# A change to a kernel

A Trainium2 kernel in raw Bass. Each change is traced through the code before it is run; then its result is given, and at the end why.

## The inputs

From the reference program:

~~~python
kernel_name = 'mk_vit_tower_cls_d1_tok_img768_r4_6a9a7d'
~~~

The reference program's inputs, by name, type and shape:

~~~text
x: float32 [32, 3, 84, 84]
cls_tok: float32 [1, 1, 192]
L0_tok_W: float32 [192, 3, 16, 16]
L0_tok_b: float32 [192]
L0_attn_W_attn: float32 [192, 576]
L0_attn_b_attn: float32 [576]
L0_attn_W_proj: float32 [192, 192]
L0_attn_b_proj: float32 [192]
L0_ffn_norm1_w: float32 [192]
L0_ffn_w_qkv: float32 [192, 1152]
L0_ffn_w_out: float32 [768, 192]
L0_ffn_norm2_w: float32 [192]
L0_ffn_w_router: float32 [192, 16]
L0_ffn_w_gate_up: float32 [16, 192, 768]
L0_ffn_w_down: float32 [16, 384, 192]
~~~

## The kernel

This version passes the check below. Parts that the changes do not touch are left out, as marked.

~~~python
from contextlib import ExitStack
import numpy as np
import concourse.bass as bass
from concourse import mybir
F32 = mybir.dt.float32
I32 = mybir.dt.int32
U32 = mybir.dt.uint32
ALU = mybir.AluOpType
ACT = mybir.ActivationFunctionType
AX = mybir.AxisListType
IMAGES, CH, SIDE, PATCH = 32, 3, 84, 16
GRID = SIDE // PATCH
S = GRID * GRID + 1
D = 192
C = 96
PK = CH * PATCH * PATCH // 128
IPT = 4
TILES = IMAGES // IPT
GT = 2
GROUPS = TILES // GT
GI = GT * IPT
CT = GI * S
H1, HD1 = 12, 16
HC = C // HD1
G, R, HD2 = 3, 4, 64
# ... lines 26 to 29 left out
PADS = (32 - S) * IPT * TILES
# ... lines 31 to 47 left out
for _name, _w in (("pos", D), ("who", 128), ("eye", 128), ("neghalf", 2 * GT), ("number", TILES), ("spare", TABLE_TILES),
                  ("mask1", S), ("head_of_row", HC),
                  ("group_of_row", G), ("turn", 4 * S), ("before", 128), ("ones", 128),
# ... lines 51 to 56 left out
_F = {}
_n = 0
for _name, _w in (("bcls", D), ("wpatch", PK * D), ("wqkv1", 2 * 3 * D), ("wproj", 2 * D), ("small", 16),
                  ("bprow", D), ("wqk2", 2 * 5 * 2 * C), ("wv2", 2 * D), ("wout", 6 * D), ("wr", 2 * E),
                  ("w2row", D)):
    _F[_name] = (_n, _w)
    _n += _w
NFRONT = _n
# ... lines 65 to 68 left out
def build_tower(nc, xp, fw, cst, wgu, wdn, moe_in, slots, resid, parts, out):
    ctx = ExitStack()
    with ctx:
        def sb(name, shape, dt=F32):
            return ctx.enter_context(nc.sbuf_tensor(name, shape, dt))
        def sem(name):
            return ctx.enter_context(nc.semaphore(name))
        big = sb("experts", [128, GU0 + E * 3 * FF])
        front = sb("front", [128, NFRONT])
# ... lines 78 to 80 left out
        probs2 = sb("probs2", [104, GT * G * IPT * 32])
        by_key = sb("probs2_by_key", [128, G * GT * IPT * R * S])
        attended2 = sb("attended2", [128, (R + 2) * GT * 128])
# ... lines 84 to 97 left out
        ps = [ctx.enter_context(nc.psum_tensor(f"bank{i}", [128, 512], F32)) for i in range(8)]
        def const(name, rows=128):
            a, w = _C[name]
            return ct[0:rows, a:a + w]
        def fview(name, rows=128):
            a, w = _F[name]
            return front[0:rows, a:a + w]
        eye, mask1 = const("eye"), const("mask1")
        wpatch = fview("wpatch").rearrange("p (k n) -> p k n", k=PK)
        wqkv1 = fview("wqkv1", C).rearrange("p (c n) -> p c n", c=2)
        wproj = fview("wproj", C).rearrange("p (c n) -> p c n", c=2)
# ... lines 109 to 118 left out
        at = [arena0]
        def carve(n, rows=128):
# ... lines 121 to 123 left out
            return big[0:rows, a:a + n]
# ... lines 125 to 133 left out
        def stage_a(g, s, values):
# ... lines 135 to 140 left out
            w.q1_all = carve(2 * GT * 128).rearrange("p (c n) -> p c n", c=2)
            w.q1 = w.q1_all[0:C]
            w.k1 = carve(2 * CT, C).rearrange("p (c i k) -> p c i k", c=2, k=S)
            w.kbd_all = carve(2 * GI * HC * S).rearrange("p (c i h k) -> p c i h k", c=2, i=GI, h=HC)
            w.kbd = w.kbd_all[0:C]
            w.vbd = (carve(GI * D) if values is None else values[:, 0:GI * D])\
                .rearrange("p (t i g r d) -> p t i g r d", t=GT, i=IPT, g=G, r=4)
            w.scp = carve(NR * 32)
            w.s3 = w.scp.rearrange("p (h k) -> p h k", k=32)[:, :, 0:S]
            w.pT = carve(G * GT * 128)
            return w
        def stage_b(g, s, probs, keyed, attended):
            w = of_group(g, s)
            w.fTb = carve(2 * GT * 128, C)
            w.qr_all = carve(2 * R * CT).rearrange("p (e i r q) -> p e i r q", e=2, i=GI, r=R)
            w.qr = w.qr_all[0:C]
            w.tmp = carve(2 * 4 * CT, C).rearrange("p (b m e i q) -> p b m e i q", b=2, m=2, e=2, q=S)
            w.kr = carve(2 * CT, C).rearrange("p (e i k) -> p e i k", e=2, k=S)
            w.kbd2_all = carve(2 * GI * G * S).rearrange("p (e i g k) -> p e i g k", e=2, i=GI, g=G)
            w.kbd2 = w.kbd2_all[0:C]
            w.v2 = tokens()
# ... lines 162 to 171 stand in the diff
            if n in (2, 3):
                return attended2[:, (n - 2) * PK * 128:(n - 1) * PK * 128]
            return xt[:, n % 2, :]
        set0 = set1 = at[0]
        A = [stage_a(g, 0, None) for g in range(1, GROUPS)]
        set1 = at[0]
        A = [stage_a(0, 1, by_key[:, :])] + A
        B = [stage_b(g, 1, probs2[:, :], by_key[:, :], attended2[:, :]) for g in range(GROUPS - 1)]
        B += [stage_b(3, 0, None, front[:, _F["wpatch"][0]:_F["small"][0]], xt_flat)]
        assert at[0] <= set1
        at = [0]
        def over(n, rows=128):
            a = at[0]
            at[0] += n
            assert at[0] <= NFRONT
            return front[0:rows, a:a + n]
        xy = over(STEPS * D)
        at = [0]
        def under(n, rows=128):
            a = at[0]
            at[0] += n
            assert at[0] <= G * GT * IPT * R * S
            return by_key[0:rows, a:a + n]
# ... lines 195 to 199 left out
        at = [0]
# ... lines 201 to 217 left out
        at = [0]
        def wide(n, rows=128):
# ... lines 220 to 222 left out
            return xt_flat[0:rows, a:a + n]
# ... lines 224 to 241 left out
        pads_set, fill_set, filled = sem("pads_set"), sem("fill_set"), sem("filled")
# ... lines 243 to 250 left out
        zt_done, zt_ready = sem("zt_done"), sem("zt_ready")
        k_done, q_done, k_ready, q_ready = sem("k_done"), sem("q_done"), sem("k_ready"), sem("q_ready")
        v_done, v_a = sem("v_done"), sem("v_a")
        kbd_ready = sem("kbd_ready")
        s_done = [sem("s_done_a"), sem("s_done_b")]
        mask_a, mask_b = sem("mask_a"), sem("mask_b")
        max_ready = [sem("max_ready_a"), sem("max_ready_b")]
        sub_ready = [sem("sub_ready_a"), sem("sub_ready_b")]
        exp_ready = [sem("exp_ready_a"), sem("exp_ready_b")]
        sum_ready = [sem("sum_ready_a"), sem("sum_ready_b")]
        rc_ready = [sem("rc_ready_a"), sem("rc_ready_b")]
        pt_done, pt_ready = sem("pt_done"), sem("pt_ready")
        o_done, o_ready = sem("o_done"), sem("o_ready")
        ot_done, ot_ready = sem("ot_done"), sem("ot_ready")
        proj_done, h1_ready = sem("proj_done"), sem("h1_ready")
        sq_ready = sem("sq_ready")
        u_ready = [sem("u_ready_a"), sem("u_ready_b")]
        ut_done, ut_ready = sem("ut_done"), sem("ut_ready")
        v2_done, v2_ready = sem("v2_done"), sem("v2_ready")
        eo_done = sem("eo_done")
# ... lines 271 to 277 stand in the diff
        hsum_ready = sem("hsum_ready")
        tokens_out = [sem("tokens_out0"), sem("tokens_out1")]
        mt_done, mt_ready = sem("mt_done"), sem("mt_ready")
        lg_done, lg_ready = sem("lg_done"), sem("lg_ready")
        r_dve, gap_ready, eg_ready = sem("r_dve"), sem("gap_ready"), sem("eg_ready")
        ohs_ready, ranks_done, ranks_read = sem("ohs_ready"), sem("ranks_done"), sem("ranks_read")
        gates_set, idx_ready, eid_ready = sem("gates_set"), sem("idx_ready"), sem("eid_ready")
        scattered, res_out = sem("scattered"), sem("res_out")
        known_in = [sem(f"known_in{n}") for n in range(len(KNOWN))]
        extra_in = [sem(f"extra_in{n}") for n in range(LISTED)]
        entry_in = [known_in[n] for n, (a, b) in enumerate(KNOWN) for _ in range(a, b)] + extra_in
        gathered = sem("gathered")
        xtr_done, xT_ready = sem("xtr_done"), sem("xT_ready")
        gate_done, up_done, sg_ready, hT_ready = sem("gate_done"), sem("up_done"), sem("sg_ready"), sem("hT_ready")
        hh_ready, htr_done = sem("hh_ready"), sem("htr_done")
        y_done, y_ready = sem("y_done"), sem("y_ready")
        NF = FF // 128
        def parts_of(j):
            return NF * min(j, E) + max(j - E, 0)
        gate_banks, up_banks = [ps[n] for n in (0, 1, 3)], [ps[n] for n in (2, 4, 7)]
        zeros_out = sem("zeros_out")
        y_out, flat_in = sem("y_out"), sem("flat_in")
        piece_in = [sem(f"piece_in{n}") for n in range(PIECES)]
        piece_sum, piece_ready, stored = sem("piece_sum"), sem("piece_ready"), sem("stored")
        block = ctx.enter_context(nc.Block())
        def tiles_used(eng):
            return eng.value_load(ei[0:1, 3 * LISTED:3 * LISTED + 1], min_val=E, max_val=STEPS)
        def load_late(eng, n):
            a = (E - LATE + n) * 3 * D
            eng.dma_start(big[:, a:a + 3 * D], wdn[:, a:a + 3 * D]).then_inc(late_in[n], 16)
            a = (LATE - 1 - n) * 3 * FF
            eng.dma_start(big[:, GU0 + a:GU0 + a + 3 * FF], wgu[:, a:a + 3 * FF]).then_inc(late_in[n], 16)
        def spread_values(copy, w, images, done):
            for i in images:
                for r in range(4):
                    last = copy(w.vbd[32 * r:32 * r + 32, :, i, :, r, :],
# ... lines 314 to 319 stand in the diff
                for n in range(1, PHASES + 1):
                    turn = [(stage, g), (other, other_g)]
                    if stage == "B" and other == "A" and n == A_FIRST:
                        turn.reverse()
                    for what, group in turn:
                        phases[what][n - 1](group)
        def nothing(g):
            pass
        def piece(n):
            return slice(n * (FLAT // PIECES), (n + 1) * (FLAT // PIECES))
        def flat(rows):
            return rows.rearrange("a n -> (a n)").rearrange("(p m) -> p m", p=128)
        @block.sync
        def _(sp):
            def load_x(n):
                if n >= 4:
                    sp.wait_ge(patch_done, n - 1 if n >= 6 else n - 3)
                sp.dma_start(patches(n), xp[n]).then_inc(x_in[n % 4], 16)
            def load_front(name, last, done):
                a, b = _F[name][0], sum(_F[last])
                sp.dma_start(front[:, a:b], fw[:, a:b]).then_inc(done, 16)
            load_x(0)
            load_front("bcls", "wpatch", patch_w_in)
# ... lines 343 to 345 left out
            load_front("wqkv1", "small", attn_w_in)
            load_front("bprow", "bprow", bias_in)
            lo = (E // 2) * 3 * FF
            real_rows = moe_in[0:TOKENS, :].rearrange("(t i q) n -> i q t n", i=IPT, q=S)
            def tokens_to_dram(g):
                sp.wait_ge(u_ready[1], g * GT + GT)
                for i in range(IPT):
                    sp.dma_start(real_rows[i][:, g * GT:g * GT + GT, :],
                                 B[g].u[32 * i:32 * i + S, :, :]).then_inc(tokens_out[g % 2], 16)
            for g in range(GROUPS):
# ... lines 356 to 376 left out
            for g in range(1, GROUPS):
                tokens_to_dram(g)
            dst = resid.rearrange("(t i q) n -> i q t n", i=IPT, q=S)
            sp.wait_ge(hsum_ready, GROUPS)
            for i in range(IPT):
# ... lines 382 to 393 left out
            sp.wait_ge(res_out, 16 * IPT)
            sp.dma_start(flat_h, flat(resid)).then_inc(flat_in, 16)
            sp.wait_ge(hsum_ready, GROUPS)
            sp.wait_ge(lg_ready, GROUPS)
# ... lines 398 to 404 left out
            for n in range(PIECES):
                cols = piece(n)
                sp.dma_start(halves[0][:, cols], flat(parts[0:TOKENS, :])[:, cols]).then_inc(piece_in[n], 16)
            for n in range(0, PIECES, 2):
                sp.wait_ge(piece_ready, n + 1)
                sp.dma_start(flat(out)[:, piece(n)], halves[0][:, piece(n)]).then_inc(stored, 16)
            sp.wait_ge(stored, 16 * PIECES)
        @block.gpsimd
        def _(pool):
            pool.memset(zeros[:, :], 0.0).then_inc(fill_set, 1)
            pool.memset(empty[:, :, :], 0.0).then_inc(fill_set, 1)
            for g in range(2):
                pool.memset(A[g].vbd, 0.0).then_inc(pads_a, 1)
                pool.memset(A[g].scp.rearrange("p (h k) -> p h k", k=32)[:, :, S:32], 0.0).then_inc(pads_a, 1)
            pool.wait_ge(first_in, 16)
            pool.wait_ge(fill_set, 2)
            pool.tensor_copy(empty[:, :, 1].bitcast(I32), const("spare")).then_inc(fill_set, 1)
            pool.iota(empty[:, :, 2].bitcast(I32), [[1, TABLE_TILES]], base=TOPK * TOKENS,
                      channel_multiplier=TABLE_TILES).then_inc(fill_set, 1)
            for k in range(TOPK):
# ... lines 425 to 433 stand in the diff
                pool.tensor_tensor(rs[s][:, 0:cols], ve[s][:, 0:cols], const("neghalf")[:, 0:cols], ALU.pow)\
                    .then_inc(rs_ready[n], 1)
            def a1(g):
                w = A[g]
                rstd(g, 0)
            def a2(g):
                w = A[g]
                if g == 0:
                    pool.wait_ge(bias_in, 16)
                pool.wait_ge(z_ready[0], g + 1)
                pool.tensor_tensor(w.h, w.h, bprow.unsqueeze(1).to_broadcast([128, GT, D]), ALU.add).then_inc(hb_ready, 1)
            def a3(g):
# ... lines 446 to 465 stand in the diff
            def b1(g):
                w = B[g]
# ... lines 468 to 475 stand in the diff
                    pool.wait_ge(rope_mul, g * 5 + (n + 1))
                    to = w.kr if n == 0 else w.qr[:, :, :, n - 1, :]
                    pool.tensor_tensor(to, w.tmp[:, n % 2, :, 0], w.tmp[:, n % 2, :, 1], ALU.add).then_inc(rope_add, 1)
                    if n == 0 and g < 2:
                        pool.wait_ge(rope_add, g * 5 + 1)
                        for e in range(2):
                            last = pool.tensor_tensor(
                                w.kbd2[:, e], w.kr[:, e].unsqueeze(2).to_broadcast([C, GI, G, S]),
                                const("group_of_row", C).unsqueeze(1).unsqueeze(3).to_broadcast([C, GI, G, S]),
                                ALU.mult)
                        last.then_inc(kbd2_ready, 1)
            def b6(g):
                w = B[g]
                rstd(g, 3)
                pool.wait_ge(x2_ready, g * 2 + 2)
                pool.tensor_tensor(hsum[:, bass.ds(g * GT, GT), :], w.hB, w.zB, ALU.add).then_inc(hsum_ready, 1)
            def scatter(q, rows):
                pool.wait_ge(filled, 16)
                pool.wait_ge(fill_set, 4 + 2 * TOPK)
                pool.wait_ge(gates_set, TOPK * (q + 1))
                pool.wait_ge(idx_ready, q + 1)
                for n in rows:
# ... lines 498 to 504 stand in the diff
                phase(3)
            scatter(0, range(3))
            b6(2)
# ... lines 508 to 514 stand in the diff
            pool.wait_ge(tokens_out[1], 2 * 16 * IPT)
            pool.wait_ge(zeros_out, 16)
            def gather(j):
                pool.wait_ge(entry_in[j], 16)
                pool.indirect_dma_start(xy[:, j * D:j * D + D], None, moe_in,
                                        bass.IndirectOffsetOnAxis(entry[:, j * 3 + 1:j * 3 + 2].bitcast(I32), 0)
                                        ).then_inc(gathered, 16)
            def scatter_y(j):
                pool.wait_ge(y_ready, j + 1)
                pool.indirect_dma_start(parts, bass.IndirectOffsetOnAxis(entry[:, j * 3 + 2:j * 3 + 3].bitcast(I32), 0),
                                        xy[:, j * D:j * D + D], None).then_inc(y_out, 16)
            def gather_ahead(j):
                pool.wait_ge(gathered, j * 16)
                gather(j)
            gather(0)
            for j in range(1, AHEAD):
                gather_ahead(j)
            pool.wait_ge(eid_ready, 1)
            used = tiles_used(pool)
            for j in range(E):
                scatter_y(j)
# ... lines 536 to 547 left out
        def _(act):
# ... lines 549 to 552 left out
            for g in range(2):
                act.activation(A[g].q1_all[C:128].rearrange("p c (i q) -> p (c i) q", q=32),
                               eye[C:128, C:128].unsqueeze(1).to_broadcast([32, 2 * GI, 32]), ACT.Copy)
                act.activation(A[g].kbd_all[C:128].rearrange("p c i h k -> p (c i h) k"),
                               mask1[C:128].unsqueeze(1).to_broadcast([32, 2 * GI * HC, S]), ACT.Copy).then_inc(mask_a, 1)
            def mask_rows(w):
                act.activation(w.qr_all[C:C + S, 0].rearrange("p i r q -> p (i r) q"),
                               eye[C:C + S, C:C + S].unsqueeze(1).to_broadcast([S, GI * R, S]), ACT.Copy)
                act.activation(w.kbd2_all[C:C + S, 0].rearrange("p i g k -> p (i g) k"),
                               mask1[C:C + S].unsqueeze(1).to_broadcast([S, GI * G, S]), ACT.Copy).then_inc(mask_b, 1)
            def a2(g):
                w = A[g]
                act.wait_ge(zt_done, g + 1)
                act.activation(w.fTa, w.ps[1][0:C, :], ACT.Copy).then_inc(zt_ready, 1)
            def copy_values(w, images):
                spread_values(lambda to, src: act.activation(to, src, ACT.Copy), w, images, v_a)
            def a3(g):
# ... lines 570 to 573 left out
                for c in range(2):
                    act.activation(w.k1[:, c].rearrange("p i k -> p (i k)"), w.ps[2][0:C, CT * c:CT * c + CT],
                                   ACT.Identity, bias=small[:, 2 + c:3 + c]).then_inc(k_ready, 1)
                act.wait_ge(q_done, g + 1)
# ... lines 578 to 585 left out
            def a4(g):
# ... lines 587 to 589 left out
            def a5(g):
                w = A[g]
                act.wait_ge(pt_done, g * 2 + 1)
                act.activation(w.pT[:, 0:512], w.ps[3][:, :], ACT.Copy).then_inc(pt_ready, 1)
                act.wait_ge(pt_done, g * 2 + 2)
                act.activation(w.pT[:, 512:768], w.ps[0][:, 0:256], ACT.Copy).then_inc(pt_ready, 1)
# ... lines 596 to 599 left out
                    act.activation(w.fTa[:, 256 * c:256 * c + 256], w.ps[2][0:C, 256 * c:256 * c + 256], ACT.Identity,
                                   bias=small[:, 4 + c:5 + c]).then_inc(ot_ready, 1)
            def b1(g):
                w = B[g]
                act.wait_ge(ut_done, g + 1)
                for c in range(2):
                    act.activation(w.fTb[:, 256 * c:256 * c + 256], w.ps[0][0:C, 256 * c:256 * c + 256], ACT.Identity,
                                   scale=small[:, 6 + c:7 + c]).then_inc(ut_ready, 1)
                if g in (0, 3):
                    mask_rows(w)
            def b2(g):
                w = B[g]
                act.wait_ge(v2_done, g + 1)
                act.activation(w.v2.rearrange("p t n -> p (t n)"), w.ps[1][:, 0:GT * D], ACT.Copy).then_inc(v2_ready, 1)
            def b3(g):
                w = B[g]
                act.wait_ge(sub_ready[1], g + 1)
                act.activation(w.sc[0:104, :], w.sc[0:104, :], ACT.Exp, scale=HD2 ** -0.5).then_inc(exp_ready[1], 1)
                if g < 2:
                    copy_values(A[g + 2], (2, 3))
            def b4(g):
# ... lines 621 to 642 stand in the diff
                for t in range(GT):
                    act.wait_ge(x2_ready, g * 2 + (t + 1))
                    act.activation(w.u[:, t, :], w.zB[:, t, :], ACT.Square,
                                   accum_out=ms[:, t:t + 1]).then_inc(sq_ready, 1)
            def b7(g):
                w = B[g]
                act.wait_ge(mt_done, g + 1)
                act.activation(w.fTb, w.ps[1][0:C, :], ACT.Copy).then_inc(mt_ready, 1)
            def gate_exp(q):
                act.wait_ge(gap_ready, q + 1)
                act.activation(eg[:, :], gap[:, :], ACT.Exp).then_inc(eg_ready, 1)
            def copy_ranks(q):
                act.wait_ge(ranks_done, q + 1)
                act.activation(ranks[:, :], ps[5][:, RANKS:], ACT.Copy).then_inc(ranks_read, 1)
            def keys(g):
                w = B[g]
                act.wait_ge(rope_add, g * 5 + 1)
                for n in range(G):
                    last = act.activation(w.kbd2[:, :, :, n, :], w.kr, ACT.Identity,
                                          scale=const("group_of_row", C)[:, n:n + 1])
                last.then_inc(kbd2_ready, 1)
            stages([nothing, a2, a3, a4, a5, nothing, a7, nothing], [b1, b2, b3, b4, b5, b6, b7, nothing])
# ... lines 665 to 684 left out
            act.wait_ge(lg_ready, GROUPS)
            act.wait_ge(hsum_ready, GROUPS)
            act.wait_ge(tokens_out[0], 2 * 16 * IPT)
            act.wait_ge(tokens_out[1], 2 * 16 * IPT)
# ... lines 689 to 692 left out
            def copy_x(j):
                act.wait_ge(xtr_done, j + 1)
                act.activation(xT[:, 0:128], ps[6][:, 0:128], ACT.Copy)
                for half in range(2):
                    last = act.activation(xT[64 * half:64 * half + 64, 128 + 128 * half:256 + 128 * half],
                                          ps[6][0:64, 128:256], ACT.Copy)
# ... lines 699 to 706 left out
            def copy_h(j):
                act.wait_ge(htr_done, j - E + 1)
                act.activation(hT[j % 2], ps[4][:, 0:FF], ACT.Copy).then_inc(hT_ready, 1)
# ... lines 710 to 731 left out
        def _(dve):
# ... lines 733 to 752 left out
            def softmax(g, n, w, rows):
                s3 = w.s3
                banks = [w.ps[(1 if n == 0 else 0) + t][0:rows, 0:12 * S].rearrange("p (h k) -> p h k", h=12)
                         for t in range(GT)]
                for t in range(GT):
                    dve.wait_ge(s_done[n], g * GT + (t + 1))
                    dve.tensor_reduce(mx[w.s][0:rows, 12 * t:12 * t + 12], banks[t], AX.X, ALU.max)\
                       .then_inc(max_ready[n], 1)
                for t in range(GT):
                    dve.wait_ge(max_ready[n], g * GT + (t + 1))
                    last = dve.tensor_tensor(s3[:, 12 * t:12 * t + 12, :], banks[t],
                                             mx[w.s][0:rows, 12 * t:12 * t + 12].unsqueeze(2).to_broadcast([rows, 12, S]),
                                             ALU.subtract)
                last.then_inc(sub_ready[n], 1)
            def row_sums(g, n, w, rows):
                s3 = w.s3
                dve.wait_ge(exp_ready[n], g + 1)
                dve.tensor_reduce(sm[w.s][0:rows, :], s3, AX.X, ALU.add).then_inc(sum_ready[n], 1)
                dve.wait_ge(sum_ready[n], g + 1)
                dve.reciprocal(rc[w.s][0:rows, :], sm[w.s][0:rows, :]).then_inc(rc_ready[n], 1)
# ... lines 773 to 783 left out
            def a1(g):
# ... lines 785 to 791 left out
            def a3(g):
# ... lines 793 to 801 left out
            def a4(g):
# ... lines 803 to 809 left out
            def a6(g):
                w = A[g]
                dve.wait_ge(o_done, g + 1)
                dve.tensor_tensor(w.o1.rearrange("p t (h d) -> p (t h) d", h=H1),
                                  w.ps[1][:, 0:GT * D].rearrange("p (h d) -> p h d", d=HD1),
                                  rc[w.s][:, :].unsqueeze(2).to_broadcast([128, NR, HD1]), ALU.mult).then_inc(o_ready, 1)
            def a8(g):
# ... lines 817 to 824 left out
                if g >= 2:
                    dve.wait_ge(tokens_out[g % 2], 16 * IPT)
# ... lines 827 to 829 left out
            def b2(g):
                w = B[g]
                for n in range(5):
# ... lines 833 to 835 left out
                    eo = w.ps[(2, 3, 0)[n % 3]][0:C, 0:2 * CT].rearrange("p (e i q) -> p e i q", e=2, i=GI)
                    turn = const("turn", C).rearrange("p (m e q) -> p m e q", m=2, e=2)
                    for m in range(2):
                        last = dve.tensor_tensor(w.tmp[:, n % 2, m], eo,
                                                 turn[:, m].unsqueeze(2).to_broadcast([C, 2, GI, S]), ALU.mult)
                    last.then_inc(rope_mul, 1)
            def b3(g):
                softmax(g, 1, B[g], 104)
                weigh(g)
            def weigh(g):
                w = B[g]
                row_sums(g, 1, w, 104)
                dve.wait_ge(pads_set, 1 if B[g].s else 2)
                for t in range(GT):
                    last = dve.tensor_tensor(
                        w.p2[:, t, :, :, 0:S],
                        w.sc[0:104, t * 12 * S:(t + 1) * 12 * S].rearrange("p (i g k) -> p g i k", i=IPT, g=G),
                        rc[w.s][0:104, 12 * t:12 * t + 12].rearrange("p (i g) -> p g i", i=IPT).unsqueeze(3)
                        .to_broadcast([104, G, IPT, S]), ALU.mult)
                last.then_inc(p2_ready, 1)
            def b4(g):
                w = B[g]
# ... lines 858 to 872 stand in the diff
                    dve.wait_ge(wo_done, g * GT + (t + 1))
                    dve.tensor_tensor(w.zB[:, t, :], w.ps[(3, 0)[t]][:, 0:D], w.zB[:, t, :], ALU.add).then_inc(x2_ready, 1)
                dve.wait_ge(sq_ready, g * GT + GT)
                dve.tensor_scalar(ve[1][:, :], ms[:, :], 1.0 / D, RMS_EPS, ALU.mult, ALU.add).then_inc(ve_ready[3], 1)
                dve.wait_ge(rs_ready[3], g + 1)
                for t in range(GT):
                    dve.scalar_tensor_tensor(w.u[:, t, :], w.zB[:, t, :], rs[1][:, t:t + 1], w2row,
                                             ALU.mult, ALU.mult).then_inc(u_ready[1], 1)
            def b8(g):
                w = B[g]
                dve.wait_ge(lg_done, g + 1)
                dve.tensor_copy(lg[:, bass.ds(g * (GT * E), GT * E)], w.ps[2][:, 0:GT * E]).then_inc(lg_ready, 1)
            done = [0]
            def then(ins):
                done[0] += 1
                ins.then_inc(r_dve, 1)
                dve.wait_ge(r_dve, done[0])
            def choose(q):
                ts = range(RT * q, RT * q + RT)
                tiles = slice(RT * q, RT * q + RT)
# ... lines 893 to 907 left out
            def place(q):
                tiles = slice(RT * q, RT * q + RT)
# ... lines 910 to 929 left out
            stages([a1, nothing, a3, a4, a5, a6, nothing, a8], [nothing, b2, b3, b4, b5, b6, nothing, b8])
# ... lines 931 to 1005 left out
        def _(pe):
            mm = pe.matmul
# ... lines 1008 to 1017 left out
            def keep_busy(bank, count):
                for _ in range(count):
                    mm(bank[:, 0:96], eye, eye[:, 0:96], start=True, stop=True)
            def patch(g, t):
# ... lines 1022 to 1026 left out
                for k in range(PK):
                    last = mm(bank[:, D * t:D * t + D], patches(n)[:, 128 * k:128 * k + 128], wpatch[:, k, :],
                              start=(k == 0), stop=(k == PK - 1))
                last.then_inc(patch_done, 1)
            def a1(g):
# ... lines 1032 to 1034 left out
            def a2(g):
# ... lines 1036 to 1040 left out
            def a3(g):
# ... lines 1042 to 1045 left out
                for c in range(2):
                    for k in range(2):
                        last = mm(w.ps[2][0:C, CT * c:CT * c + CT], wqkv1[:, k, D + C * c:D + C * c + C], real(w.fTa, k),
                                  start=(k == 0), stop=(k == 1))
                last.then_inc(k_done, 1)
                for t in range(GT):
                    for k in range(2):
                        last = mm(w.ps[0][:, D * t:D * t + D], w.fTa[:, 256 * k + 128 * t:256 * k + 128 * t + 128],
                                  wqkv1[:, k, 2 * D:3 * D], start=(k == 0), stop=(k == 1))
# ... lines 1055 to 1057 left out
                for c in range(2):
                    for k in range(2):
                        last = mm(w.ps[3][0:C, 256 * c:256 * c + 256], wqkv1[:, k, C * c:C * c + C],
                                  w.fTa[:, 256 * k:256 * k + 256], start=(k == 0), stop=(k == 1))
                last.then_inc(q_done, 1)
            def a4(g):
# ... lines 1064 to 1069 left out
                for t in range(GT):
                    for i in range(IPT):
                        for c in range(2):
                            last = mm(w.ps[1 + t][32 * i:32 * i + 32, HC * S * c:HC * S * (c + 1)],
                                      w.q1_all[:, c, 128 * t + 32 * i:128 * t + 32 * i + 32],
                                      w.kbd_all[:, c, IPT * t + i].rearrange("p h k -> p (h k)"), start=True, stop=True,
                                      tile_position=(0, 32 * i))
                    last.then_inc(s_done[0], 1)
            def a5(g):
# ... lines 1079 to 1085 left out
                for n in range(G):
# ... lines 1087 to 1092 left out
            def a6(g):
                w = A[g]
                pe.wait_ge(pt_ready, g * 2 + 2)
                for t in range(GT):
                    for i in range(IPT):
                        for n in range(G):
                            a = 256 * n + 128 * t + 32 * i
                            last = mm(w.ps[1][32 * i:32 * i + 32, D * t + 64 * n:D * t + 64 * n + 64], w.pT[:, a:a + 32],
                                      w.vbd[:, t, i, n].rearrange("p r d -> p (r d)"), start=True, stop=True,
                                      tile_position=(0, 32 * i))
                last.then_inc(o_done, 1)
# ... lines 1104 to 1107 left out
            def a8(g):
                w = A[g]
                pe.wait_ge(ot_ready, g * 2 + 2)
                for t in range(GT):
                    for k in range(2):
                        last = mm(w.ps[3][:, D * t:D * t + D], w.fTa[:, 256 * k + 128 * t:256 * k + 128 * t + 128],
                                  wproj[:, k, :], start=(k == 0), stop=(k == 1))
# ... lines 1115 to 1120 left out
            def b2(g):
# ... lines 1122 to 1124 left out
                for t in range(GT):
                    for k in range(2):
                        last = mm(w.ps[1][:, D * t:D * t + D], w.fTb[:, 256 * k + 128 * t:256 * k + 128 * t + 128],
# ... lines 1128 to 1131 left out
                for n in range(5):
                    if n >= 3:
                        pe.wait_ge(rope_mul, g * 5 + (n - 2))
                    for e in range(2):
                        for k in range(2):
                            last = mm(w.ps[(2, 3, 0)[n % 3]][0:C, CT * e:CT * e + CT], wqk2[:, k, (n + 4) % 5, e, :],
                                      real(w.fTb, k), start=(k == 0), stop=(k == 1))
                    last.then_inc(eo_done, 1)
            def b3(g):
# ... lines 1141 to 1147 left out
                for t in range(GT):
                    for i in range(IPT):
                        for e in range(2):
                            last = mm(w.ps[t][0:104, G * S * i:G * S * (i + 1)],
                                      w.qr_all[0:(C + S, C)[e], e, IPT * t + i].rearrange("p r q -> p (r q)"),
                                      w.kbd2_all[0:(C + S, C)[e], e, IPT * t + i].rearrange("p g k -> p (g k)"),
                                      start=(e == 0), stop=(e == 1))
                    last.then_inc(s_done[1], 1)
            def b4(g):
                w = B[g]
                if g == 0:
                    for t in range(GT):
                        patch(3, t)
                else:
                    keep_busy(w.ps[3], (0, 14, 4, 0)[g])
                pe.wait_ge(p2_ready, g + 1)
                for n in range(G):
                    for t in range(GT):
                        a = (n % 2) * GT * 104 + 104 * t
                        last = pe.transpose(w.ps[(2, 2, 3)[n]][:, a:a + 104], w.p2[:, t, n].rearrange("p i k -> p (i k)"),
                                            eye[0:104, 0:104])
                    if n:
# ... lines 1170 to 1196 stand in the diff
                w = B[g]
                keep_busy(w.ps[1], (7, 7, 0, 8)[g])
                turned(w.ps[1], w.u, lambda t: (u_ready[1], g * GT + t + 1)).then_inc(mt_done, 1)
            def b8(g):
                w = B[g]
                pe.wait_ge(mt_ready, g + 1)
                for t in range(GT):
                    for k in range(2):
                        last = mm(w.ps[2][:, E * t:E * t + E], w.fTb[:, 256 * k + 128 * t:256 * k + 128 * t + 128],
                                  wr[:, k, :], start=(k == 0), stop=(k == 1))
                last.then_inc(lg_done, 1)
            pe.wait_ge(first_in, 16)
            pe.wait_ge(patch_w_in, 16)
            mm(ps[0][:, 0:D], const("who", 2), bcls, start=True, stop=True).then_inc(base_done, 1)
            pe.wait_ge(base_ready, 1)
            def ranks(q):
                if q:
                    keep_busy(ps[5], 8)
                pe.wait_ge(ohs_ready, q + 1)
                if q == 0:
                    pe.wait_ge(v2_ready, 3)
                flat = ohs[:, :, :].rearrange("p t e -> p (t e)")
                mm(ps[5][:, RANKS:RANKS + RT * E], const("before"), flat, start=True, stop=True)
                mm(ps[5][:, RANKS + RT * E:RANKS + 2 * RT * E], const("ones"), flat,
                   start=True, stop=True).then_inc(ranks_done, 1)
            stages([a1, a2, a3, a4, a5, a6, a7, a8], [b1, b2, b3, b4, b5, b6, b7, b8])
# ... lines 1223 to 1248 left out
            def gate_and_up(j):
                banks = (gate_banks, up_banks)
                a = GU0 + (E - 1 - j) * 3 * FF
                for c in range(NF):
                    for half in range(2):
                        rows = slice(64 * half, 64 * half + 64)
                        mm(banks[half][c][:, 0:128], big[rows, a + 2 * FF + 128 * c:a + 2 * FF + 128 * c + 128],
                           xT[rows, 128 + 128 * half:256 + 128 * half],
                           start=True, stop=False, tile_position=(64 * half, 0))
                for half, done in enumerate((gate_done, up_done)):
                    for c in range(NF):
                        b = a + FF * half + 128 * c
                        mm(banks[half][c][:, 0:128], big[:, b:b + 128], xT[:, 0:128], start=False, stop=True)\
                            .then_inc(done, 1)
            def gate_and_up_wide(e):
                for half, done in enumerate((gate_done, up_done)):
                    mm(ps[2 * half][:, 0:FF], xT[:, 128 + 128 * half:256 + 128 * half],
                       big[:, bass.ds(e * (3 * FF) + (GU0 + 2 * FF), FF)], start=True, stop=False)
                    mm(ps[2 * half][:, 0:FF], xT[:, 0:128], big[:, bass.ds(e * (3 * FF) + (GU0 + FF * half), FF)],
# ... lines 1268 to 1273 left out
            def down(j, e):
# ... lines 1275 to 1277 left out
                for k in range(NF):
                    w = big[:, j * 3 * D + D * k:j * 3 * D + D * k + D] if j < E else big[:, bass.ds(e * (3 * D) + D * k, D)]
                    last = mm(ps[5][:, 0:D], hT[j % 2][:, 128 * k:128 * k + 128], w, start=(k == 0), stop=(k == NF - 1))
# ... lines 1281 to 1316 left out
def table_of_constants():
# ... lines 1318 to 1320 left out
        at, w = _C[name]
        t[:a.shape[0], at:at + w] = a.reshape(a.shape[0], w)
    row = np.arange(128)
# ... lines 1324 to 1329 left out
    for b in range(IPT):
# ... lines 1331 to 1335 left out
    put("group_of_row", row[:C, None] // J == np.arange(G))
# ... lines 1337 to 1355 left out
    put("number", np.arange(TILES)[None, :] * IPT * S + ((row // 32) * S + np.minimum(q, S - 1))[:, None])
    put("spare", TOKENS + np.arange(128 * TABLE_TILES).reshape(128, TABLE_TILES) % 128)
    return t
def kernel(x, cls_tok, L0_tok_W, L0_tok_b, L0_attn_W_attn, L0_attn_b_attn, L0_attn_W_proj, L0_attn_b_proj,
# ... lines 1360 to 1370 left out
    def put(name, a):
        at, w = _F[name]
# ... lines 1373 to 1375 left out
    put("wpatch", chunks(f(L0_tok_W).reshape(D, -1).T, PK))
    put("wqkv1", chunks(f(L0_attn_W_attn), 2))
    put("wproj", chunks(f(L0_attn_W_proj), 2))
    wq = f(L0_ffn_w_qkv)
    q = wq[:, :G * R * HD2].reshape(D, G, R, J, 2).transpose(0, 2, 4, 1, 3)
    k = wq[:, G * R * HD2:G * (R + 1) * HD2].reshape(D, G, J, 2).transpose(0, 3, 1, 2)[:, None]
    put("wqk2", chunks(np.concatenate([q, k], 1).reshape(D, -1), 2))
    put("wv2", chunks(wq[:, G * (R + 1) * HD2:], 2))
    wo = f(L0_ffn_w_out).reshape(G * R, HD2, D)
    put("wout", np.stack([wo[[r, R + r]].reshape(128, D) for r in range(R)]
# ... lines 1386 to 1389 left out
    at = _F["small"][0]
    fw[:C, at:at + 8] = cols
    at = _F["bcls"][0]
# ... lines 1393 to 1411 left out
~~~

## The check

Each version is built for the chip and then run in the instruction-level simulator with its race detector on. The run must end, and the outputs must be finite and agree with the reference within bounds. A version can fail by a data race, a semaphore race, a deadlock, NaN or inf, wrong values, a read of memory that it has not written, or a refusal by the build. The simulator fills memory that was never written with NaN and refuses most reads of bytes that still belong to an earlier tile. The race detector takes semaphore waits and drains, with what follows from them, as order. Queue order serves between TensorE's matmuls and transposes, except in the row-tile case below; on another engine it does not order a compute instruction's write after an earlier compute instruction's read, whatever the distance. It also counts as data races, when nothing orders them, two engines on one PSUM bank and 32-partition quadrant, reads included; two matmuls from different row tiles of one tiling mode into one bank and quadrant; and two Pool instructions in which different Q7 cores both read or both write the same 16 partitions, the cores being counted from each operand's start partition. A wait on an engine's compute instruction covers its earlier compute instructions. Most reads of SBUF or PSUM bytes last written under another tensor's name are refused, padding included.

## Change 1, to the kernel above

~~~diff
--- before.py
+++ after.py
@@ -162,10 +162,10 @@
             w.sc = carve(NR * S)
             w.s3 = w.sc[0:104, :].rearrange("p (h k) -> p h k", k=S)
             w.p2 = (carve(GT * G * IPT * 32, 104) if probs is None else probs[0:104, :]).rearrange("p (t g i k) -> p t g i k", t=GT, g=G, i=IPT)
-            w.pbd = keyed[:, 0:G * GT * CT * 2].rearrange("p (g t i n) -> p g t i n", g=G, t=GT, i=IPT)
+            w.pk = keyed[:, 0:G * GT * R * S]
+            w.by_key = w.pk.rearrange("p (g t n) -> p g t n", g=G, t=GT)
             n = GT * 128
-            w.ot2a = attended[:, 0:R * n].rearrange("p (r t n) -> p r t n", r=R, t=GT)
-            w.ot2b = attended[:, R * n:(R + 2) * n].rearrange("p (r t n) -> p r t n", r=2, t=GT)
+            w.ot2 = attended[:, 0:(R + 2) * n].rearrange("p (r t n) -> p r t n", r=R + 2, t=GT)
             return w
         xt_flat = xt[:, :, :].rearrange("p b n -> p (b n)")
         def patches(n):
@@ -271,7 +271,7 @@
         rope_mul, rope_add = sem("rope_mul"), sem("rope_add")
         kbd2_ready = sem("kbd2_ready")
         p2_ready = sem("p2_ready")
-        pt2_done, pbd_a, pbd_d = sem("pt2_done"), sem("pbd_a"), sem("pbd_d")
+        pt2_done, pk_a, pk_d = sem("pt2_done"), sem("pk_a"), sem("pk_d")
         pv2_done = sem("pv2_done")
         ot2_a, ot2_d = sem("ot2_a"), sem("ot2_d")
         wo_done, x2_ready = sem("wo_done"), sem("x2_ready")
@@ -314,6 +314,10 @@
                                 w.ps[0][32 * i:32 * i + 32, 0:GT * D]
                                 .rearrange("p (t g r d) -> p t g r d", t=GT, g=G, r=4)[:, :, :, r, :])
             last.then_inc(done, 1)
+        def attended_of(w, i):
+            return w.ot2[:, :, :, 32 * i:32 * i + S].rearrange("p r t q -> p t r q")
+        def scores_times_values(w, i):
+            return w.ps[i][:, 0:GT * 6 * S].rearrange("p (t r q) -> p t r q", t=GT, r=6)
         def stages(a_phases, b_phases):
             phases = {"A": a_phases, "B": b_phases}
             for (stage, g), (other, other_g) in zip(LEAD, FOLLOW):
@@ -425,9 +429,6 @@
                 pool.tensor_copy(pay[:, k, :, 1].bitcast(I32), const("number")).then_inc(fill_set, 1)
                 pool.tensor_scalar(pay[:, k, :, 2].bitcast(I32), const("number"), float(k * TOKENS), None, ALU.add)\
                     .then_inc(fill_set, 1)
-            begin = _F["wpatch"][0]
-            ends = (_F["wqkv1"][0], _F["wproj"][0], begin + G * GT * CT * 2)
-            late_pads = [front[:, a:b] for a, b in zip((begin,) + ends[:2], ends)]
             def rstd(g, n):
                 s, cols = ((0, GT), (0, 2 * GT), None, (1, GT))[n]
                 pool.wait_ge(ve_ready[n], g + 1)
@@ -446,20 +447,11 @@
                 if g == 1:
                     pool.memset(B[0].p2[:, :, :, :, S:32], 0.0)
                     pool.wait_ge(patch_done, 4)
-                    pool.memset(B[0].ot2a, 0.0)
-                    pool.memset(B[0].ot2b, 0.0)
+                    pool.memset(B[0].ot2, 0.0).then_inc(pads_set, 1)
             def a4(g):
                 if g == 3:
                     pool.wait_ge(patch_done, TILES)
-                    pool.memset(B[3].ot2a, 0.0)
-                    pool.memset(B[3].ot2b, 0.0)
-                    pool.memset(late_pads[0], 0.0)
-                    pool.wait_ge(q_done, GROUPS)
-                    pool.memset(late_pads[1], 0.0)
-            def a6(g):
-                if g == 0:
-                    pool.wait_ge(o_done, 1)
-                    pool.memset(B[0].pbd, 0.0).then_inc(pads_set, 1)
+                    pool.memset(B[3].ot2, 0.0)
             def a8(g):
                 w = A[g]
                 rstd(g, 1)
@@ -468,8 +460,7 @@
                 if B[g].s == 0:
                     pool.wait_ge(proj_done, GROUPS)
                     pool.wait_ge(z_ready[1], GROUPS)
-                    pool.memset(B[g].p2[:, :, :, :, S:32], 0.0)
-                    pool.memset(late_pads[2], 0.0).then_inc(pads_set, 1)
+                    pool.memset(B[g].p2[:, :, :, :, S:32], 0.0).then_inc(pads_set, 1)
             def b2(g):
                 w = B[g]
                 for n in range(5):
@@ -498,7 +489,7 @@
                     t, k = q * RT + n // TOPK, n % TOPK
                     pool.indirect_dma_start(slots, bass.IndirectOffsetOnAxis(sidx[:, k, t:t + 1], 0),
                                             pay[:, k, t, :], None).then_inc(scattered, 16)
-            stages([a1, a2, a3, a4, nothing, a6, nothing, a8],
+            stages([a1, a2, a3, a4, nothing, nothing, nothing, a8],
                    [b1, b2, nothing, nothing, nothing, b6, nothing, nothing])
             for phase in (b1, b2):
                 phase(2)
@@ -508,7 +499,7 @@
             scatter(0, range(3, 5))
             b6(3)
             scatter(0, range(5, TOPK * RT))
-            pool.wait_ge(pv2_done, 9)
+            pool.wait_ge(pv2_done, 3)
             pool.memset(xT[:, 128:384], 0.0).then_inc(x_zeros, 1)
             scatter(1, range(TOPK * RT))
             pool.wait_ge(tokens_out[0], 2 * 16 * IPT)
@@ -621,22 +612,12 @@
                 w = B[g]
                 act.wait_ge(pads_set, 1 if B[g].s else 2)
                 act.wait_ge(pt2_done, g * 2 + 1)
-                for i in range(IPT):
-                    rows = slice(32 * i, 32 * i + 32)
-                    last = act.activation(w.pbd[rows, 0:2, :, i, :].rearrange("p g t n -> p (g t) n"),
-                                          w.ps[2][rows, 0:4 * 104].rearrange("p (a n) -> p a n", a=4), ACT.Copy)
-                last.then_inc(pbd_a, 1)
+                act.activation(w.pk[:, 0:4 * 104], w.ps[2][:, 0:4 * 104], ACT.Copy).then_inc(pk_a, 1)
             def b5(g):
                 w = B[g]
-                act.wait_ge(pv2_done, g * 3 + 1)
-                act.activation(w.ot2a[:, :, 0, :].rearrange("p r (i q) -> p r i q", i=IPT)[:, :, :, 0:S],
-                               w.ps[0][:, 0:IPT * R * S].rearrange("p (i r q) -> p r i q", i=IPT, r=R),
-                               ACT.Copy).then_inc(ot2_a, 1)
-                act.wait_ge(pv2_done, g * 3 + 3)
-                for t in range(GT):
-                    last = act.activation(w.ot2b[:, :, t, :].rearrange("p r (i q) -> p r i q", i=IPT)[:, :, :, 0:S],
-                                          w.ps[2][:, CT * t:CT * t + CT].rearrange("p (i r q) -> p r i q", i=IPT, r=2),
-                                          ACT.Copy)
+                act.wait_ge(pv2_done, g + 1)
+                for i in range(2):
+                    last = act.activation(attended_of(w, i), scores_times_values(w, i), ACT.Copy)
                 last.then_inc(ot2_a, 1)
             def b6(g):
                 w = B[g]
@@ -858,15 +839,13 @@
                 if g == 0:
                     embed(3)
                 dve.wait_ge(pt2_done, g * 2 + 2)
-                for i in range(IPT):
-                    rows = slice(32 * i, 32 * i + 32)
-                    last = dve.tensor_copy(w.pbd[rows, 2, :, i, :], w.ps[3][rows, 0:2 * 104].rearrange("p (a n) -> p a n", a=2))
-                last.then_inc(pbd_d, 1)
+                dve.tensor_copy(w.pk[:, 4 * 104:6 * 104], w.ps[3][:, 0:2 * 104]).then_inc(pk_d, 1)
             def b5(g):
                 w = B[g]
-                dve.wait_ge(pv2_done, g * 3 + 2)
-                dve.tensor_copy(w.ot2a[:, :, 1, :].rearrange("p r (i q) -> p r i q", i=IPT)[:, :, :, 0:S],
-                                w.ps[1][:, 0:IPT * R * S].rearrange("p (i r q) -> p r i q", i=IPT, r=R)).then_inc(ot2_d, 1)
+                dve.wait_ge(pv2_done, g + 1)
+                for i in range(2, IPT):
+                    last = dve.tensor_copy(attended_of(w, i), scores_times_values(w, i))
+                last.then_inc(ot2_d, 1)
             def b6(g):
                 w = B[g]
                 for t in range(GT):
@@ -1170,27 +1149,30 @@
                         last.then_inc(pt2_done, 1)
             def b5(g):
                 w = B[g]
-                pe.wait_ge(pbd_a, g + 1)
-                pe.wait_ge(pbd_d, g + 1)
+                pe.wait_ge(pk_a, g + 1)
+                pe.wait_ge(pk_d, g + 1)
                 for t in range(GT):
                     for n in range(2):
-                        last = mm(w.ps[t][64 * n:64 * n + 64, 0:IPT * R * S], w.v2[:, t, 64 * n:64 * n + 64],
-                                  w.pbd[:, n, t].rearrange("p i n -> p (i n)"), start=True, stop=True,
-                                  tile_position=(0, 64 * n))
-                    last.then_inc(pv2_done, 1)
-                for t in range(GT):
+                        for i in range(IPT):
+                            rows = slice(32 * i, 32 * i + 32)
+                            a = 6 * S * t
+                            mm(w.ps[i][64 * n:64 * n + 64, a:a + R * S], w.v2[rows, t, 64 * n:64 * n + 64],
+                               w.by_key[rows, n, t], start=True, stop=True, tile_position=(32 * i, 64 * n))
                     for odd in range(2):
-                        last = mm(w.ps[2][64 * odd:64 * odd + 64, CT * t:CT * t + CT], w.v2[:, t, 128:192],
-                                  w.pbd[:, 2, t].rearrange("p i (r o q) -> p i r o q", r=2, o=2)[:, :, :, odd, :],
-                                  start=True, stop=True, tile_position=(0, 64 * odd))
+                        for i in range(IPT):
+                            rows = slice(32 * i, 32 * i + 32)
+                            a = 6 * S * t + R * S
+                            last = mm(w.ps[i][64 * odd:64 * odd + 64, a:a + 2 * S], w.v2[rows, t, 128:192],
+                                      w.by_key[rows, 2, t].rearrange("p (r o q) -> p r o q", r=2, o=2)[:, :, odd, :],
+                                      start=True, stop=True, tile_position=(32 * i, 64 * odd))
                 last.then_inc(pv2_done, 1)
             def b6(g, tiles=range(GT)):
                 w = B[g]
-                pe.wait_ge(ot2_a, g * 2 + 2)
+                pe.wait_ge(ot2_a, g + 1)
                 pe.wait_ge(ot2_d, g + 1)
                 for t in tiles:
                     for k in range(6):
-                        last = mm(w.ps[(3, 0)[t]][:, 0:D], w.ot2a[:, k, t, :] if k < R else w.ot2b[:, k - R, t, :],
+                        last = mm(w.ps[(3, 0)[t]][:, 0:D], w.ot2[:, k, t, :],
                                   wout[:, k, :], start=(k == 0), stop=(k == 5))
                     last.then_inc(wo_done, 1)
             def b7(g):
~~~

### Trace

1. Hunks in order.
- stage_b: `pbd` becomes `pk` (3*2*4*26 = 624 columns) with view `by_key`. `ot2a`/`ot2b` merge into `ot2` (6 x 2 x 128 = 1536 columns).
- Semaphores `pbd_a`, `pbd_d` are renamed `pk_a`, `pk_d`.
- New helpers `attended_of` and `scores_times_values`.
- Pool: `late_pads` and a6 go. `pads_set` moves to the `ot2` memset in a3(1) and the `p2` memset in b1(3). `pv2_done` 9 becomes 3.
- ACT b4: one copy of ps[2] to pk 0:416. ACT b5: images 0 and 1 from ps[0], ps[1].
- DVE b4: ps[3] to pk 416:624. DVE b5: images 2 and 3 from ps[2], ps[3].
- PE b5: 32-row tiles, image i into ps[i]. PE b6: `ot2_a` g+1, and one `ot2`.

2. Layout of pk. The transposes put (n,t) at `a = (n % 2) * GT * 104 + 104 * t`: 0, 104, 208, 312 in ps[2] for n=0,1, and 0, 104 in ps[3] for n=2. Copied flat, block (n,t) starts at 208n+104t, which is exactly "p (g t n)" with n=104. The two copies cover 0:624, so no read of pk meets unwritten columns. Rows are 32i+k, and rows k=26..31 come from the zeroed pads of p2.

3. Do the row tiles give the same product? Image i uses `w.v2[rows, t, ...]` and `w.by_key[rows, n, t]` with rows 32i..32i+31, so the contraction is over that image's keys only. That replaces the block-diagonal zeros. Pad keys multiply zero by v2 rows that the former matmul also read in full. For n=2 the view "p (r o q)" is 2*2*26 = 104, and [:, :, odd, :] gives 52 columns against `a:a + 2 * S`. Agreed.

4. PSUM columns: t=0 holds 0:104 and 104:156, t=1 holds 156:260 and 260:312. The bank has 512. `scores_times_values` reads 0:312 as (t, r=6, q); `attended_of` gives (t, r, q) of shape 2,6,26. r=0..3 carries group n on partitions 64n, r=4,5 carries group 2 with head 2*(r-4)+odd on partitions 64*odd. The old ot2a/ot2b had this arrangement, and `w.ot2[:, k, t, :]` selects the same k, so `wout` still matches.

5. Operand legality. K=32, M=64, operands start at partition 32i, output at 64n, `tile_position=(32 * i, 64 * n)`. The Trainium skill's TensorE page asks that the row position match the SBUF start and the column position the PSUM start, at 0/32/64/96; both do. It describes composed row and column positions, though its measured examples use equal 32-sized tiles. Passing lines use 64-wide columns and 64-high rows separately; the mixed 32x64 form is the one residual doubt. The copies have a partition dim plus three dims, fp32, on ACT or DVE, which may read PSUM.

6. Do different row tiles meet in one bank? Bank index is i and row tile is i, for every n, odd and t. So in `b5` each bank sees a single row tile. The two column tiles of a bank use disjoint quadrants. Each matmul has start=True and nothing accumulates, so the clearing described on the PSUM page costs no data.

7. PE writes after earlier bank users. ps[0], ps[1]: the scores were read by DVE, and `p2_ready` was waited in b4. ps[2]: read by ACT, `pk_a` g+1. ps[3] is new here: read by DVE, `pk_d` g+1. In group 0 DVE also runs `embed(3)` first, but that precedes the copy carrying `pk_d`, so its read is covered even if its bank, whose lines are left out, is ps[3]. Full-row transposes into ps[2]/ps[3] before the tiled writes are ordered through the same waits.

8. Readers and later writers. ACT and DVE wait `pv2_done` g+1, values 1, 2, 3, 4. The sole increment is on the last matmul of b5, and the check counts earlier ones as covered. ACT holds ps[0], ps[1] and DVE ps[2], ps[3], so no bank is shared. PE b6 waits `ot2_a` g+1 (one increment per group) and `ot2_d` g+1 before writing ps[3] and ps[0]. b7 and b8 reuse ps[1] and ps[2] after these waits.

9. The removed a6 wait, `o_done` 1. by_key 0:1536 is A[0].vbd, read by PE in a6(0), and pk of B[0] now overwrites 0:624 without that wait. Is the write ordered after the read? ACT waits `pt2_done` 1 and DVE `pt2_done` 2, both from PE instructions of b4(0), later than a6(0) in the PE stream. PE's completion order makes the vbd reads finished. Pool's a8 has only `rstd`, which needs nothing from that wait.

10. `pads_set` value 1 now follows the p2 memset and `pool.wait_ge(patch_done, 4)`, which protects patches(2) and (3) in attended2. DVE waits it in `weigh`, ACT in b4, before either writes ot2. It fires without waiting on attention, so no cycle appears. Value 2 comes in b1(3), after a4(3) waited `patch_done` 8 and cleared B[3].ot2. All increments are Pool's, in order.

11. Group 3: pk lies in front at wpatch (1152 columns), so 624 fits. The last wpatch read is the patch of tile 7. ACT waits `pads_set` 2, as does DVE in weigh, behind `patch_done` 8. pk no longer reaches wqkv1 or wproj, so the dropped `q_done` wait guarded only removed memsets. B[3].p2 keeps `proj_done` and `z_ready`.

12. Reuse between groups: ACT's pk write in group 1 follows `pt2_done` 3, after PE's b5(0); its ot2 write follows `pv2_done` 2, after b6(0). DVE likewise. Pool's xT memset waits `pv2_done` 3, meaning b5(2) done; 9 meant the same before. Any other wait on these semaphores in left-out lines cannot be judged; no printed one keeps an old count.

13. ps[5] is also used by `ranks`. The old b5 wrote a set's ps[1] as well, with a cross-engine reader there, and b6(2) still waits for both readers, so the change puts no unprotected reader there on the printed lines.

14. Weighing: no fault is found. The riskiest accesses are the pk write over A[0].vbd, closed by `act.wait_ge(pt2_done, g * 2 + 1)`, and the new PE write to ps[3], closed by `pe.wait_ge(pk_d, g + 1)`. What remains is the 32x64 tile form and unseen waits. The forecast is that the version passes.

Verdict before the run: it passes the check (chance of passing: 83 in 100).

### Result

The version passed the check. It also gave the right result on a Trainium2 chip.

## Why change 1 passed

A near version failed with a data race:

~~~text
PsumBankConflict: PSUM bank conflict (core 0): PE WRITE(bank4) and the earlier PE WRITE(bank4) both use PSUM bank 4, partitions 0-31, and nothing orders them: the earlier instruction is PE instruction #303 and engine PE is only synchronized with PE instructions through #284. PSUM collision: two Tensor Engine matmuls from different row tiles (stationary operands at SBUF partitions 0 and 32, tiling mode 32x64) write the same PSUM bank quadrant (partitions 0-63 and 0-63) without ordering. The PE array runs different row tiles of one tiling mode concurrently; on trn2 this is NRT error 1004 (PSUM_COLLISION) at 4 or more fp32 columns per matmul and silently wrong sums at 1-2 columns.
[cut]
~~~

From that version to this one (the hunks that bear on the fault; 4 others are left out):

~~~diff
--- before.py
+++ after.py
@@ -316,4 +315,8 @@
                                 .rearrange("p (t g r d) -> p t g r d", t=GT, g=G, r=4)[:, :, :, r, :])
             last.then_inc(done, 1)
+        def attended_of(w, i):
+            return w.ot2[:, :, :, 32 * i:32 * i + S].rearrange("p r t q -> p t r q")
+        def scores_times_values(w, i):
+            return w.ps[i][:, 0:GT * 6 * S].rearrange("p (t r q) -> p t r q", t=GT, r=6)
         def stages(a_phases, b_phases):
             phases = {"A": a_phases, "B": b_phases}
@@ -615,13 +616,7 @@
             def b5(g):
                 w = B[g]
-                act.wait_ge(pv2_done, g * 3 + 1)
-                act.activation(w.ot2a[:, :, 0, :].rearrange("p r (i q) -> p r i q", i=IPT)[:, :, :, 0:S],
-                               w.ps[0][:, 0:IPT * R * S].rearrange("p (i r q) -> p r i q", i=IPT, r=R),
-                               ACT.Copy).then_inc(ot2_a, 1)
-                act.wait_ge(pv2_done, g * 3 + 3)
-                for t in range(GT):
-                    last = act.activation(w.ot2b[:, :, t, :].rearrange("p r (i q) -> p r i q", i=IPT)[:, :, :, 0:S],
-                                          w.ps[2][:, CT * t:CT * t + CT].rearrange("p (i r q) -> p r i q", i=IPT, r=2),
-                                          ACT.Copy)
+                act.wait_ge(pv2_done, g + 1)
+                for i in range(2):
+                    last = act.activation(attended_of(w, i), scores_times_values(w, i), ACT.Copy)
                 last.then_inc(ot2_a, 1)
             def b6(g):
@@ -848,7 +843,8 @@
             def b5(g):
                 w = B[g]
-                dve.wait_ge(pv2_done, g * 3 + 2)
-                dve.tensor_copy(w.ot2a[:, :, 1, :].rearrange("p r (i q) -> p r i q", i=IPT)[:, :, :, 0:S],
-                                w.ps[1][:, 0:IPT * R * S].rearrange("p (i r q) -> p r i q", i=IPT, r=R)).then_inc(ot2_d, 1)
+                dve.wait_ge(pv2_done, g + 1)
+                for i in range(2, IPT):
+                    last = dve.tensor_copy(attended_of(w, i), scores_times_values(w, i))
+                last.then_inc(ot2_d, 1)
             def b6(g):
                 w = B[g]
@@ -1155,18 +1151,17 @@
                 w = B[g]
                 pe.wait_ge(pk_a, g + 1)
+                pe.wait_ge(pk_d, g + 1)
                 for t in range(GT):
                     for n in range(2):
                         for i in range(IPT):
                             rows = slice(32 * i, 32 * i + 32)
-                            last = mm(w.ps[t][64 * n:64 * n + 64, R * S * i:R * S * (i + 1)], w.v2[rows, t, 64 * n:64 * n + 64],
-                                      w.by_key[rows, n, t], start=True, stop=True, tile_position=(32 * i, 64 * n))
-                    last.then_inc(pv2_done, 1)
-                pe.wait_ge(pk_d, g + 1)
-                for t in range(GT):
+                            a = 6 * S * t
+                            mm(w.ps[i][64 * n:64 * n + 64, a:a + R * S], w.v2[rows, t, 64 * n:64 * n + 64],
+                               w.by_key[rows, n, t], start=True, stop=True, tile_position=(32 * i, 64 * n))
                     for odd in range(2):
                         for i in range(IPT):
                             rows = slice(32 * i, 32 * i + 32)
-                            a = CT * t + 2 * S * i
-                            last = mm(w.ps[2][64 * odd:64 * odd + 64, a:a + 2 * S], w.v2[rows, t, 128:192],
+                            a = 6 * S * t + R * S
+                            last = mm(w.ps[i][64 * odd:64 * odd + 64, a:a + 2 * S], w.v2[rows, t, 128:192],
                                       w.by_key[rows, 2, t].rearrange("p (r o q) -> p r o q", r=2, o=2)[:, :, odd, :],
                                       start=True, stop=True, tile_position=(32 * i, 64 * odd))
~~~

The easiest place to break is PE's `b5`. Each product now contracts over one image's 32 key rows (26 keys and padding), so matmuls of four row tiles are issued one after another with no wait between them.

The PSUM page states the deciding rule. Two TensorE matmuls from different row tiles of one tiling mode must not write one bank and quadrant at once, and the queue does not protect them.

The line that keeps it right is `mm(w.ps[i][64 * n:64 * n + 64, a:a + R * S], ... tile_position=(32 * i, 64 * n))`. The `odd` loop likewise writes `w.ps[i]` at row `32 * i`. In `b5` bank i thus receives only row tile i, and its two column tiles sit in separate quadrants.

The near version chose the bank by t (`w.ps[t]`), and used `w.ps[2]` for the third group. All four row tiles landed in one bank at different columns, which does not help. Its message reports bank 4 and stationary operands at partitions 0 and 32 in mode 32x64: likely the i=0 and i=1 matmuls at t=0, n=0.

Using four banks brings in `w.ps[3]`, which DVE reads in `b4`. `pe.wait_ge(pk_d, g + 1)` now stands before all products and orders that read. A four-bank version without that earlier wait was not run.

The trace in hindsight. The forecast was right. Step 6 decided it: bank index and row tile are both i, which is exactly what the near version lacked. Step 7 closed the new use of ps[3] through `pk_d`. The recounts hold: 624 pk columns, 1536 ot2 columns, 312 of 512 in each bank, and `pv2_done` reaching 3 after b5(2). Step 5's doubt about the 32x64 form is settled by the pass in the check and the right result on the chip. Step 12 left open unseen waits on the renamed or recounted semaphores, and the pass shows none is broken. Step 13 leaned on the place of `ranks` in left-out lines.

To carry over. When a block-diagonal matmul is split into row tiles, list the row tile and PSUM bank of every matmul: different row tiles of one tiling mode need different banks or quadrants, or a wait or an explicit drain between them, since disjoint columns do not separate them. Then check the previous reader of any bank newly brought in.
